# A change to a kernel

A Trainium2 kernel in raw Bass. Each change is traced through the code before it is run; then its result is given, and at the end why.

## The inputs

The reference program's inputs, by name, type and shape:

~~~text
L0_attn_a_x: float32 [32, 256, 128]
L0_attn_a_mu_x: float32 [128]
L0_attn_a_W_x1: float32 [128, 160]
L0_attn_a_W_x2: float32 [128, 5, 32]
L0_attn_a_x_bias: float32 [5, 128]
L0_attn_a_W_r: float32 [128, 64]
L0_attn_a_W_w1: float32 [128, 64]
L0_attn_a_W_w2: float32 [64, 64]
L0_attn_a_b_w2: float32 [64]
L0_attn_a_W_k: float32 [128, 64]
L0_attn_a_W_v: float32 [128, 128]
L0_attn_a_W_g: float32 [128, 128]
L0_attn_a_u: float32 [16, 4]
L0_attn_a_gn_w: float32 [128]
L0_attn_a_gn_b: float32 [128]
L0_attn_a_W_o: float32 [128, 128]
L0_attn_b_wq: float32 [128, 128]
L0_attn_b_bq: float32 [128]
L0_attn_b_wk: float32 [128, 128]
L0_attn_b_bk: float32 [128]
L0_attn_b_wv: float32 [128, 128]
L0_attn_b_bv: float32 [128]
L0_attn_b_wg: float32 [128, 128]
L0_attn_b_bg: float32 [128]
L0_attn_b_wo: float32 [128, 128]
L0_attn_b_bo: float32 [128]
L0_attn_b_wd: float32 [16, 128]
L0_attn_b_bd: float32 [16]
L0_attn_b_gamma: float32 [128]
L0_attn_b_beta: float32 [128]
L0_ffn_router_w: float32 [8, 128]
L0_ffn_w1: float32 [8, 128, 512]
L0_ffn_b1: float32 [8, 512]
L0_ffn_w2: float32 [8, 512, 128]
L0_ffn_b2: float32 [8, 128]
L1_attn_a_A: float32 [128, 128]
L1_attn_a_B_w: float32 [128, 128]
L1_attn_a_C_w: float32 [128, 128]
L1_attn_a_D: float32 [128]
L1_attn_b_Wr: float32 [1024, 128]
L1_attn_b_br: float32 [1024]
L1_attn_b_Wk: float32 [1024, 128]
L1_attn_b_bk: float32 [1024]
L1_attn_b_Wv: float32 [1024, 128]
L1_attn_b_bv: float32 [1024]
L1_attn_b_Wo: float32 [128, 1024]
L1_attn_b_bo: float32 [128]
L1_attn_b_time_decay: float32 [1024]
L1_attn_b_U: float32 [1024]
L1_ffn_w1: float32 [128, 512]
L1_ffn_b1: float32 [512]
L1_ffn_w2: float32 [512, 128]
L1_ffn_b2: float32 [128]
~~~

## The kernel

This version passes the check below. Parts that the changes do not touch are left out, as marked.

~~~python
import concourse.bass as bass
from concourse import mybir
from contextlib import ExitStack
import numpy as np
F32 = mybir.dt.float32
F16 = mybir.dt.float16
BF16 = mybir.dt.bfloat16
U32 = mybir.dt.uint32
ALU = mybir.AluOpType
ACT = mybir.ActivationFunctionType
AX = mybir.AxisListType
P = 128
D = 128
T = 256
B = 32
TOK = B * T
TILES = TOK // P
GT = 4
NG = TILES // GT
GW = GT * P
LN_EPS = 1e-5
class Core:
    pass
def open_core(nc, ctx):
    k = Core()
    k.nc = nc
    k.sb = lambda name, shape, dt=F32: ctx.enter_context(nc.sbuf_tensor(name, shape, dt))
    k.X = k.sb("X", [P, TILES + 2 * GT, D])
    k.ident = k.sb("ident", [P, P])
    k.neg_half = k.sb("neg_half", [P, GT])
    k.stats = k.sb("stats", [P, GT, 6])
    k.mean = k.sb("mean", [P, GT])
    k.diff = k.sb("diff", [P, GT])
    k.dev = k.sb("dev", [P, GT])
    k.vareps = k.sb("vareps", [P, GT])
    k.rstd = k.sb("rstd", [P, GT])
# ... lines 37 to 47 stand in the diff
    nc.vector.scalar_tensor_tensor(out=k.dev[:], in0=dev_e, scalar=D * LN_EPS, in1=dev_o, op0=ALU.add, op1=ALU.add).then_inc(s["ln_tick"], 1)
    nc.vector.tensor_tensor(k.mean[:], mean_e, mean_o, ALU.add).then_inc(s["ln_tick"], 1)
    dve.wait_ge(s["ln_tick"], base + GT + 1)
    nc.vector.scalar_tensor_tensor(out=k.diff[:], in0=k.diff[:], scalar=D / 4, in1=k.diff[:], op0=ALU.mult, op1=ALU.mult).then_inc(s["ln_tick"], 1)
    dve.wait_ge(s["ln_tick"], base + GT + 4)
    nc.vector.tensor_tensor(k.dev[:], k.dev[:], k.diff[:], ALU.add).then_inc(s["ln_tick"], 1)
    nc.vector.tensor_scalar(k.mean[:], k.mean[:], 0.5, None, ALU.mult).then_inc(s["ln_tick"], 1)
    dve.wait_ge(s["ln_tick"], base + GT + 5)
    nc.vector.tensor_scalar(k.vareps[:], k.dev[:], 1.0 / D, None, ALU.mult).then_inc(s["ln_tick"], 1)
# ... lines 57 to 63 stand in the diff
    pool.wait_ge(s["ln_tick"], g * LN_TICKS + GT + 7)
    k.nc.gpsimd.tensor_tensor(k.rstd[:], k.vareps[:], k.neg_half[:], ALU.pow).then_inc(s["ln_rstd"], 1)
def at_least(eng, sem, v):
    if not (isinstance(v, int) and v <= 0):
        eng.wait_ge(sem, v)
def sems(nc, ctx, stage, names):
    named = {n: ctx.enter_context(nc.semaphore(stage + n)) for n in names.split()}
    def zero():
        with nc.Block() as block:
            @block.gpsimd
            def _(pool):
                runs = []
                for n in sorted(h.num for h in named.values()):
                    if runs and runs[-1].stop == n:
                        runs[-1] = range(runs[-1].start, n + 1)
# ... lines 79 to 82 left out
    ctx.callback(zero)
    return named
def stage_load(nc, k, x, x_in, loads):
    with ExitStack() as ctx:
        s = sems(nc, ctx, "ld_", "x w zero ident")
        block = ctx.enter_context(nc.Block())
        xg = x.rearrange("b (h p) d -> p (b h) d", p=P)
        n = TILES // 4
        half = len(loads) // 2
        @block.sync
        def _(sp):
            nc.sync.dma_start(k.X[:, 0:n, :], xg[:, 0:n, :]).then_inc(s["x"], 16)
            for dst, src in loads[:half]:
                nc.sync.dma_start(dst, src).then_inc(s["w"], 16)
            for q in range(1, 4):
                nc.sync.dma_start(k.X[:, q * n:(q + 1) * n, :], xg[:, q * n:(q + 1) * n, :]).then_inc(x_in, 16)
            sp.wait_ge(s["w"], 16 * len(loads))
            sp.wait_ge(s["x"], 16)
        @block.scalar
        def _(act):
            for dst, src in loads[half:]:
                nc.scalar.dma_start(dst, src).then_inc(s["w"], 16)
        @block.gpsimd
        def _(pool):
            nc.gpsimd.memset(k.X[:, TILES:TILES + 2 * GT, :], 0.0)
            nc.gpsimd.memset(k.neg_half[:], -0.5)
            nc.gpsimd.memset(k.ident[:], 0.0).then_inc(s["zero"], 1)
            pool.wait_ge(s["zero"], 1)
            nc.gpsimd.affine_select(out=k.ident[:], in_=k.ident[:], compare_op=ALU.not_equal, fill=1.0,
                                    base=0, pattern=[[-1, P]], channel_multiplier=1).then_inc(s["ident"], 1)
            pool.wait_ge(s["ident"], 1)
def stage_ffn(nc, k, tag, w1, b1, w2, b2rep, out=None):
    HID = w1.shape[1]
    NJ = HID // P
    with ExitStack() as ctx:
        s = sems(nc, ctx, tag, "ln_tick ln_rstd turned xT_ready up_done gelu_done down_done bias_done res_done stored")
        ps = lambda name, shape: ctx.enter_context(nc.psum_tensor(tag + name, shape, F32))
        turn = ps("turn", [P, 2, GW])
        hid = ps("hid", [P, NJ, GW])
        y = ps("y", [P, 2, GW])
        xT = ctx.enter_context(nc.sbuf_tensor(tag + "xT", [P, 2, GW], F32))
        hT = ctx.enter_context(nc.sbuf_tensor(tag + "hT", [P, NJ, GW], F32))
        block = ctx.enter_context(nc.Block())
        if out is not None:
# ... lines 127 to 129 left out
            def _(sp):
                for a, b in PARTS:
                    sp.wait_ge(s["res_done"], b)
                    nc.sync.dma_start(og[:, a * GT:b * GT, :], k.X[:, a * GT:b * GT, :]).then_inc(s["stored"], 16)
                sp.wait_ge(s["stored"], 16 * len(PARTS))
        @block.vector
        def _(dve):
            def ln(g, slot, wait):
                def xn_free():
                    if wait:
                        dve.wait_ge(s["turned"], g - 1)
                layernorm_dve(k, s, dve, g, slot, xn_free)
            def residual(g, slot):
                dve.wait_ge(s["down_done"], g + 1)
                dve.wait_ge(s["bias_done"], g + 1)
                xg = k.X[:, bass.ds(g * GT, GT), :].rearrange("p a b -> p (a b)")
                nc.vector.tensor_tensor(xg, y[:, slot, :], xg, ALU.add).then_inc(s["res_done"], 1)
            ln(0, 0, False)
            ln(1, 1, False)
            for u in range(2):
                ln(u + 2, u, True)
# ... lines 151 to 156 left out
            dve.wait_ge(s["res_done"], NG)
        @block.gpsimd
        def _(pool):
            layernorm_pool(k, s, pool, 0)
            layernorm_pool(k, s, pool, 1)
            def one(g):
                layernorm_pool(k, s, pool, g + 2)
                pool.wait_ge(s["ln_tick"], (g + 1) * LN_TICKS)
                xg = k.X[:, bass.ds(g * GT, GT), :]
                nc.gpsimd.tensor_tensor(xg, xg, b2rep[:, None, :].to_broadcast([P, GT, D]), ALU.add).then_inc(s["bias_done"], 1)
# ... lines 167 to 169 left out
        def _(pe):
            def turn_in(g, slot, wait):
                pe.wait_ge(s["ln_tick"], (g + 1) * LN_TICKS)
                if wait:
                    pe.wait_ge(s["xT_ready"], g - 1)
                for i in range(GT):
                    m = nc.tensor.transpose(turn[:, slot, i * P:(i + 1) * P], k.xn[:, slot, i, :], k.ident[:])
                m.then_inc(s["turned"], 1)
            def up(g, slot, wait):
                pe.wait_ge(s["xT_ready"], g + 1)
# ... lines 180 to 184 left out
            def down(g, slot, wait):
                if wait:
                    pe.wait_ge(s["res_done"], g - 1)
                for j in range(NJ):
                    pe.wait_ge(s["gelu_done"], g * NJ + j + 1)
                    for i in range(GT):
                        m = nc.tensor.matmul(y[:, slot, i * P:(i + 1) * P], lhsT=hT[:, j, i * P:(i + 1) * P],
                                             rhs=w2[:, j, :], start=(j == 0 and i == 0), stop=(j == NJ - 1),
                                             skip_group_check=True)
# ... lines 194 to 208 left out
        def _(act):
            def evac(g, slot, wait):
                act.wait_ge(s["turned"], g + 1)
                if wait:
                    act.wait_ge(s["up_done"], (g - 1) * NJ)
                nc.scalar.copy(xT[:, slot, :], turn[:, slot, :]).then_inc(s["xT_ready"], 1)
# ... lines 215 to 233 left out
HK = HA * KD
def stage_rwkv(nc, k, tag, w, x_in):
    with ExitStack() as ctx:
        s = sems(nc, ctx, tag, "pre ln_tick ln_rstd turned xT_ready delta_done xm_done low_done low_out mus_done dm_done xi_done xk_done "
                 "tw_done tw_out rk_done rk_out w_done ew_done dec_done v_done kv_done gate_done th_done gg_done "
                 "scan_done q_done rs_done oc_done sq_done var_done ln_done y0_done norm z_done y_done res_done zero")
        ps = lambda name, shape: ctx.enter_context(nc.psum_tensor(tag + name, shape, F32))
        sb = lambda name, shape, dt=F32: ctx.enter_context(nc.sbuf_tensor(tag + name, shape, dt))
        bank = ps("bank", [P, 6, GW])
        vp = ps("vp", [P, 2, 2, T])
        xT = sb("xT", [P, 2, T + 1])
# ... lines 245 to 253 left out
        S = sb("S", [P, VD, T + 1])
# ... lines 255 to 268 left out
        BANK = {"turn": 0, "gate": 2, "var": 3, "low0": 1, "low1": 0, "m0": 4, "m1": 2, "m2": 3, "m3": 1, "m4": 0,
# ... lines 270 to 272 left out
        at = {n: bank[:, b, :] for n, b in BANK.items()}
        block = ctx.enter_context(nc.Block())
        @block.vector
        def _(dve):
# ... lines 277 to 280 left out
            def ln(p, slot, wait):
                def xn_free():
                    if wait:
                        dve.wait_ge(s["turned"], p - 1)
                layernorm_dve(k, s, dve, p, slot, xn_free)
# ... lines 286 to 305 left out
            def outer(p, slot):
# ... lines 307 to 331 left out
            def finish(p, slot, later):
# ... lines 333 to 346 left out
                if later:
                    dve.wait_ge(s["y_done"], p)
                nc.vector.tensor_tensor(z[:], nt[:, 0, :], gg[:, slot, :], ALU.mult).then_inc(s["z_done"], 1)
                dve.wait_ge(s["z_done"], p + 1)
            def residual(p):
                dve.wait_ge(s["y_done"], p + 1)
                xg = k.X[:, bass.ds(p * GT, GT), :].rearrange("p a b -> p (a b)")
                nc.vector.tensor_tensor(xg, at["y"], xg, ALU.add).then_inc(s["res_done"], 1)
# ... lines 355 to 367 left out
            dve.wait_ge(s["zero"], 1)
# ... lines 369 to 381 left out
            dve.wait_ge(s["res_done"], NG)
        @block.gpsimd
        def _(pool):
            nc.gpsimd.memset(S[:, :, 0:1], 0.0)
            nc.gpsimd.memset(xT[:, :, 0:1], 0.0).then_inc(s["zero"], 1)
            def shift(p, later):
                pool.wait_ge(s["xT_ready"], p + 1)
# ... lines 389 to 418 left out
        def _(pe):
            def turn_in(p, slot):
                pe.wait_ge(s["ln_tick"], (p + 1) * LN_TICKS)
                for i in range(GT):
                    mm = nc.tensor.transpose(at["turn"][:, i * P:(i + 1) * P], k.xn[:, slot, i, :], k.ident[:])
                mm.then_inc(s["turned"], 1)
# ... lines 425 to 466 left out
            def heads(p):
                at_least(pe, s["res_done"], p)
                for v in range(4):
                    pe.wait_ge(s["rs_done"], 4 * p + v + 1)
                    for a in range(2):
                        for b in range(2):
                            half = slice(b * HK, (b + 1) * HK)
# ... lines 474 to 479 left out
            def out(p):
                pe.wait_ge(s["z_done"], p + 1)
                for i in range(GT):
                    mm = nc.tensor.matmul(at["y"][:, i * P:(i + 1) * P], lhsT=z[:, i * P:(i + 1) * P], rhs=w["a_wo"][:],
                                          start=True, stop=True)
                mm.then_inc(s["y_done"], 1)
# ... lines 486 to 524 left out
        def _(act):
            act.wait_ge(s["pre"], 3)
            act.wait_ge(s["zero"], 1)
            def evac(p, later):
                act.wait_ge(s["turned"], p + 1)
                if later:
                    act.wait_ge(s["xk_done"], 2 * p)
                    act.wait_ge(s["xi_done"], 3 * p)
                nc.scalar.copy(x, seq(at["turn"])).then_inc(s["xT_ready"], 1)
# ... lines 534 to 578 left out
HG = 4
# ... lines 580 to 592 left out
def retention_project(nc, k, tag, w, scr, VO, XM):
    with ExitStack() as ctx:
# ... lines 595 to 597 left out
        ps = lambda name, shape: ctx.enter_context(nc.psum_tensor(tag + name, shape, F32))
        sb = lambda name, shape, dt=F32: ctx.enter_context(nc.sbuf_tensor(tag + name, shape, dt))
        turn = ps("turn", [P, GW])
# ... lines 601 to 603 left out
        xT = sb("xT", [P, 2, GW])
# ... lines 605 to 614 left out
        block = ctx.enter_context(nc.Block())
        @block.vector
        def _(dve):
            def ln(g, slot, wait, between=None):
                def xn_free():
                    if between:
                        between()
                    if wait:
                        dve.wait_ge(s["turned"], g - 1)
                layernorm_dve(k, s, dve, g, slot, xn_free)
# ... lines 625 to 669 left out
        def _(act):
            def evac(g, slot, wait):
                act.wait_ge(s["turned"], g + 1)
                if wait:
                    act.wait_ge(s["v_done"], g - 1)
                    act.wait_ge(s["sum_done"], g - 1)
                nc.scalar.copy(xT[:, slot, :], turn[:]).then_inc(s["xT_ready"], 1)
# ... lines 677 to 700 left out
        def _(pe):
            def turn_in(g, slot):
                pe.wait_ge(s["ln_tick"], (g + 1) * LN_TICKS)
                at_least(pe, s["xT_ready"], g)
                for i in range(GT):
                    m = nc.tensor.transpose(turn[:, i * P:(i + 1) * P], k.xn[:, slot, i, :], k.ident[:])
                m.then_inc(s["turned"], 1)
# ... lines 708 to 730 left out
        def _(sp):
            def store(g, slot):
                at = bass.ds(g * GW, GW)
# ... lines 734 to 744 left out
def retention_decay(nc, k, tag, w, scr, XM, LD):
    with ExitStack() as ctx:
        s = sems(nc, ctx, tag, "pre mm th e ld ldd back parts r_out")
        BL = B * HB // P
        ps = ctx.enter_context(nc.psum_tensor(tag + "ps", [HB, B], F32))
        sb = lambda name, shape, dt=F32: ctx.enter_context(nc.sbuf_tensor(tag + name, shape, dt))
# ... lines 751 to 757 left out
        block = ctx.enter_context(nc.Block())
        @block.tensor
        def _(pe):
            nc.tensor.matmul(ps[:], lhsT=w["c_wd"][:], rhs=XM[:], start=True, stop=True).then_inc(s["mm"], 1)
        @block.scalar
        def _(act):
            act.wait_ge(s["pre"], 2)
            act.wait_ge(s["mm"], 1)
            nc.scalar.activation(t[:], ps[:], ACT.Tanh, scale=0.5 / T, bias=hb[:, 0:1]).then_inc(s["th"], 1)
            act.wait_ge(s["th"], 1)
            nc.scalar.activation(t[:], t[:], ACT.Exp, scale=-4 * LN2, bias=ec[:, 0:1]).then_inc(s["e"], 1)
            act.wait_ge(s["e"], 1)
            nc.scalar.preload_act_table_set("natural_log_exp_and_others")
            nc.scalar.activation(t[:], t[:], ACT.Ln, scale=-1.0, bias=1.0).then_inc(s["ld"], 1)
# ... lines 772 to 798 left out
def retention_attend(nc, k, tag, w, scr, VO, LD):
    with ExitStack() as ctx:
# ... lines 801 to 803 left out
        ps = lambda name, shape: ctx.enter_context(nc.psum_tensor(tag + name, shape, F32))
        sb = lambda name, shape, dt=F32: ctx.enter_context(nc.sbuf_tensor(tag + name, shape, dt))
# ... lines 806 to 816 left out
        E = sb("E", [P, 8, 4, P])
# ... lines 818 to 820 left out
        rec = sb("rec", [P, HG, HG])
        O = sb("O", [P, 2, HB, HD])
        LEAD = 3
        block = ctx.enter_context(nc.Block())
        def load_ka(sp, i, u):
            b = i * 2 + u
            at_least(sp, s["a_done"], HB * (b - 1))
            at = bass.ds(b * T, T)
# ... lines 829 to 1018 left out
        def _(act):
# ... lines 1020 to 1023 left out
            def evac(b, g):
                act.wait_ge(s["pv_done"], HG * b + g + 1)
                if g == 0:
                    at_least(act, s["t_done"], 2 * b)
                nc.scalar.copy(pvs[:, g, :], pv[:, g % 2, 0:T]).then_inc(s["ev_done"], 1)
            def place(b):
                act.wait_ge(s["o_done"], b + 1)
                act.wait_ge(s["vs_done"], b + 1)
                nc.scalar.copy(VO[:, bass.ds(b * 2, 2), :], misc[:, 1:3, :]).then_inc(s["vo_done"], 1)
# ... lines 1033 to 1058 left out
        def _(pool):
# ... lines 1060 to 1064 left out
            def iteration(i, u, last=False):
                b = i * 2 + u
                for h in range(HB):
# ... lines 1068 to 1071 left out
                    diag = E[:, h % 8, 0:4:3, :]
# ... lines 1073 to 1081 left out
def retention_finish(nc, k, tag, w, scr, VO):
    with ExitStack() as ctx:
        s = sems(nc, ctx, tag, "st mv mm dm sqd var ve rst ab gin0 gin1 za_done zb_done z_done y_done bias_done res_done nh")
        gin = (s["gin0"], s["gin1"])
        ps = lambda name, shape: ctx.enter_context(nc.psum_tensor(tag + name, shape, F32))
        sb = lambda name, shape, dt=F32: ctx.enter_context(nc.sbuf_tensor(tag + name, shape, dt))
# ... lines 1088 to 1101 left out
        block = ctx.enter_context(nc.Block())
# ... lines 1103 to 1119 left out
            def out(g, slot):
                pe.wait_ge(s["z_done"], g + 1)
                at_least(pe, s["res_done"], g - 1)
                for i in range(GT):
                    m = nc.tensor.matmul(y[:, slot, i * P:(i + 1) * P], lhsT=z[:, 2, i * P:(i + 1) * P], rhs=w["c_wo"][:],
                                         start=True, stop=True, skip_group_check=True)
                m.then_inc(s["y_done"], 1)
# ... lines 1127 to 1132 left out
        def _(dve):
# ... lines 1134 to 1164 left out
            def residual(g, slot):
                dve.wait_ge(s["y_done"], g + 1)
                dve.wait_ge(s["bias_done"], g + 1)
                xg = k.X[:, bass.ds(g * GT, GT), :].rearrange("p a b -> p (a b)")
                nc.vector.tensor_tensor(xg, y[:, slot, :], xg, ALU.add).then_inc(s["res_done"], 1)
# ... lines 1170 to 1183 left out
        def _(pool):
# ... lines 1185 to 1189 left out
            def one(g):
                xg = k.X[:, bass.ds(g * GT, GT), :]
# ... lines 1192 to 1203 left out
def stage_wkv(nc, k, tag, w):
# ... lines 1205 to 1211 left out
    UN = 2 * NCC * 2
    N = NG * UN
    with ExitStack() as ctx:
# ... lines 1215 to 1218 left out
        ps = lambda name, shape: ctx.enter_context(nc.psum_tensor(tag + name, shape, F32))
        sb = lambda name, shape, dt=F32: ctx.enter_context(nc.sbuf_tensor(tag + name, shape, dt))
# ... lines 1221 to 1227 left out
        xT = sb("xT", [P, 2, T + 1])
# ... lines 1229 to 1237 left out
        at_ = sb("at", [P, 4, GW])
        lnd = sb("lnd", [P, 2, GW])
        y0 = sb("y0", [P, 2, GW])
        rec = sb("rec", [P, 2, GW])
# ... lines 1242 to 1253 left out
        block = ctx.enter_context(nc.Block())
        seq = lambda ap: ap.rearrange("p (b t) -> p b t", b=2)
        place = lambda m: ((m % UN) // 4, (m % UN) // 2 % 2, m % 2)
        @block.sync
        def _(sp):
            sp.wait_ge(s["pre_v"], 6)
            for dst, row in ((ubk[:], 1), (decay[0:3, :], 0), (decay[3:6, :], 2), (brr[:], 3), (bvr[:], 4)):
                nc.sync.dma_start(dst, terms[row:row + 1, :, :]).then_inc(s["pre_dma"], 16)
            sp.wait_ge(s["pre_dma"], 80)
        @block.vector
        def _(dve):
# ... lines 1265 to 1279 left out
            def ln(g, slot, wait, between=None):
                def xn_free():
                    if between:
                        between()
                    if wait:
                        dve.wait_ge(s["turned"], g - 1)
                layernorm_dve(k, s, dve, g, slot, xn_free)
# ... lines 1287 to 1303 left out
            def products(n, m):
                q = m % NE4
                dve.wait_ge(s["v_done"], n + 1)
                dve.wait_ge(s["clip_done"], n + 1)
                at_least(dve, s["ca_done"], n - 1)
                nc.vector.tensor_tensor(ev[:, m % 2, :], vp[:], ee[:, q, 0, :], ALU.mult).then_inc(s["ev_done"], 1)
                nc.vector.tensor_tensor(euv[:, m % 2, :], vp[:], ee[:, q, 1, :], ALU.mult).then_inc(s["euv_done"], 1)
# ... lines 1311 to 1334 left out
            def residual(g):
                dve.wait_ge(s["y_done"], (g + 1) * UN)
                dve.wait_ge(s["bias_done"], g + 1)
                xg = k.X[:, bass.ds(g * GT, GT), :]
                nc.vector.tensor_tensor(xg, y[:], xg, ALU.add).then_inc(s["res_done"], 1)
# ... lines 1340 to 1375 left out
        def _(pool):
# ... lines 1377 to 1394 left out
            def group(g, first):
                for m in range(UN):
# ... lines 1397 to 1399 left out
                    if m == 3:
                        pool.wait_ge(s["ln_tick"], (g + 1) * LN_TICKS)
                        xg = k.X[:, bass.ds(g * GT, GT), :]
# ... lines 1403 to 1411 left out
        def _(pe):
            pe.wait_ge(s["pre_v"], 9)
            pe.wait_ge(s["pre_dma"], 80)
            def turn_in(g, slot):
                pe.wait_ge(s["ln_tick"], (g + 1) * LN_TICKS)
                for i in range(GT):
                    mm = nc.tensor.transpose(gt[:, i * P:(i + 1) * P], k.xn[:, slot, i, :], k.ident[:])
                mm.then_inc(s["turned"], 1)
# ... lines 1420 to 1506 left out
        def _(act):
            act.wait_ge(s["pre_p"], 1)
            def evac(g, wait):
                act.wait_ge(s["turned"], g + 1)
                if wait:
                    act.wait_ge(s["mixed"], 6 * g)
                nc.scalar.copy(xT[:, :, 1:T + 1], seq(gt[:])).then_inc(s["act_tick"], 1)
                for i, n in enumerate("rkv"):
                    mm = nc.scalar.activation(part[:, i, :, 0:T - 1], seq(gt[:])[:, :, 1:T], ACT.Copy, scale=1.0 - EPS[n])
                mm.then_inc(s["xT_ready"], 1)
# ... lines 1517 to 1541 left out
            def back(n, m):
                act.wait_ge(s["tr_done"], n + 1)
                at_least(act, s["y_done"], n - 1)
                turned = gt[:].rearrange("p (c t) -> p c t", c=GT)
# ... lines 1546 to 1579 left out
NE = 8
CAP = 2 * T // NE + 1
ROUNDS = -(-CAP // 8)
NJH = 4
QB = 4
NQ = B // QB
SL = NE * CAP
NCH = 5
# ... lines 1588 to 1590 left out
def stage_route(nc, k, tag, w, xn_d, val_d, idx_d):
    with ExitStack() as ctx:
        s = sems(nc, ctx, tag, "ln_tick ln_rstd xn_done turned xT_ready logits stored0 stored1 soft exp_done rows work top0 top1 out")
        ps = lambda name, shape: ctx.enter_context(nc.psum_tensor(tag + name, shape, F32))
        sb = lambda name, shape, dt=F32: ctx.enter_context(nc.sbuf_tensor(tag + name, shape, dt))
        turn = ps("turn", [P, 2, GW])
        lg = ps("lg", [P, TILES, NE])
        rows = ps("rows", [P, 2, T])
        xT = sb("xT", [P, 2, GW])
# ... lines 1600 to 1611 left out
        mean = sb("mean", [P, 2, GT])
        vareps = sb("vareps", [P, 2, GT])
        rstd = sb("rstd", [P, 2, GT])
        block = ctx.enter_context(nc.Block())
# ... lines 1616 to 1631 left out
        def _(dve):
# ... lines 1633 to 1639 left out
                nc.vector.tensor_tensor(k.diff[:], mean_e, mean_o, ALU.subtract).then_inc(s["ln_tick"], 1)
                nc.vector.scalar_tensor_tensor(out=k.dev[:], in0=dev_e, scalar=D * LN_EPS, in1=dev_o, op0=ALU.add, op1=ALU.add)\
                    .then_inc(s["ln_tick"], 1)
                nc.vector.tensor_tensor(mean[:, u, :], mean_e, mean_o, ALU.add).then_inc(s["ln_tick"], 1)
# ... lines 1644 to 1647 left out
                nc.vector.tensor_tensor(k.dev[:], k.dev[:], k.diff[:], ALU.add).then_inc(s["ln_tick"], 1)
                nc.vector.tensor_scalar(mean[:, u, :], mean[:, u, :], 0.5, None, ALU.mult).then_inc(s["ln_tick"], 1)
                dve.wait_ge(s["ln_tick"], g * MOMENTS + GT + 5)
                nc.vector.tensor_scalar(vareps[:, u, :], k.dev[:], 1.0 / D, None, ALU.mult).then_inc(s["ln_tick"], 1)
# ... lines 1652 to 1670 left out
            nc.vector.tensor_reduce(mx[:], lg[:], AX.X, ALU.max).then_inc(s["soft"], 1)
# ... lines 1672 to 1674 left out
            nc.vector.tensor_reduce(sm[:], ex[:], AX.X, ALU.add).then_inc(s["soft"], 1)
# ... lines 1676 to 1701 left out
        def _(pool):
            with pool.Fori(0, NG // 2) as i:
                for u in range(2):
                    g = i * 2 + u
                    pool.wait_ge(s["ln_tick"], (g + 1) * MOMENTS)
                    nc.gpsimd.tensor_tensor(rstd[:, u, :], vareps[:, u, :], k.neg_half[:], ALU.pow).then_inc(s["ln_rstd"], 1)
        @block.tensor
        def _(pe):
            def turn_in(g, slot, wait):
                pe.wait_ge(s["xn_done"], (g + 1) * GT)
                if wait:
                    pe.wait_ge(s["xT_ready"], g - 1)
                for i in range(GT):
                    mm = nc.tensor.transpose(turn[:, slot, i * P:(i + 1) * P], k.xn[:, slot, i, :], k.ident[:])
                mm.then_inc(s["turned"], 1)
            def logits(g, slot):
                pe.wait_ge(s["xT_ready"], g + 1)
# ... lines 1719 to 1738 left out
        def _(act):
            def evac(g, slot, wait):
                act.wait_ge(s["turned"], g + 1)
                if wait:
                    act.wait_ge(s["logits"], g - 1)
                nc.scalar.copy(xT[:, slot, :], turn[:, slot, :]).then_inc(s["xT_ready"], 1)
# ... lines 1745 to 1751 left out
def stage_experts(nc, k, tag, w, xn_d, val_d, idx_d):
    with ExitStack() as ctx:
        s = sems(nc, ctx, tag, "const slots cols_ps cols high low stage0 stage1 onehot misc misc_free up_done gelu_done "
                 "down_done y_done sel_done")
        ps = lambda name, shape: ctx.enter_context(nc.psum_tensor(tag + name, shape, F32))
        sb = lambda name, shape, dt=F32: ctx.enter_context(nc.sbuf_tensor(tag + name, shape, dt))
# ... lines 1758 to 1762 left out
        both = sb("both", [B, 2, SL])
# ... lines 1764 to 1769 left out
        xg = sb("xg", [P, 2, NE, QB, CAP])
# ... lines 1771 to 1774 left out
        stage = (s["stage0"], s["stage1"])
        block = ctx.enter_context(nc.Block())
# ... lines 1777 to 1782 left out
        def _(sp):
            def load(q, slot, wait):
# ... lines 1785 to 1788 left out
                nc.sync.dma_start(xs[:, slot, :, :], xn_d[bass.ds(q * 2 * QB, 2 * QB), :, :].rearrange("a p d -> p a d"))\
                    .then_inc(stage[slot], 16)
                nc.sync.dma_start(ir[:, slot, :, :].rearrange("p b s -> p (b s)"),
                                  idx_d[bass.ds(q * QB * NE, QB * NE), :].rearrange("r c -> (r c)").partition_broadcast(P))\
                    .then_inc(stage[slot], 16)
# ... lines 1794 to 1802 left out
            for u in range(2):
                sp.wait_ge(stage[u], 32 * (NQ // 2))
# ... lines 1805 to 1819 left out
        def _(dve):
            dve.wait_ge(s["const"], 2)
            def onehot(q, slot, b):
                if b == 0:
                    dve.wait_ge(stage[slot], 16 * (q - slot) + 32)
# ... lines 1825 to 1834 left out
            def y_out(q, e):
                dve.wait_ge(s["down_done"], q * NE + e + 1)
                nc.vector.tensor_scalar(yT[:, :, e, :], yp[:, e % 2, 0:QW].rearrange("p (b c) -> p b c", b=QB),
                                        w["m_b2"][:, e:e + 1], None, ALU.add).then_inc(s["y_done"], 1)
            def select(q, n):
                b, c = n // NCH, n % NCH
                nc.vector.tensor_scalar(sel[:, b, c, :], steps[0:CH, :], cols[:, 1, c, bass.ds(q * QB + b, 1)],
                                        cols[:, 0, c, bass.ds(q * QB + b, 1)], ALU.is_equal, ALU.mult).then_inc(s["sel_done"], 1)
            def tail(q, number):
                for i, (kind, b, part) in enumerate(tail_order):
                    bank = (8 + i) % 4
                    dve.wait_ge(s["misc"], number + i + 1)
                    if kind == "t":
                        c0, c1 = split[part]
                        nc.vector.tensor_copy(ys[:, b % 2, c0:c1, :].rearrange("p c d -> p (c d)"),
                                              misc[0:CH, bank, 0:(c1 - c0) * D]).then_inc(s["misc_free"], 1)
                    else:
                        xb = k.X[:, bass.ds((q * QB + b) * 2, 2), :].rearrange("p a d -> p (a d)")
                        nc.vector.tensor_tensor(xb, misc[:, bank, 0:2 * D], xb, ALU.add).then_inc(s["misc_free"], 1)
# ... lines 1854 to 1883 left out
        def _(pe):
# ... lines 1885 to 1897 left out
            def up(q, slot, e, j, later):
# ... lines 1899 to 1903 left out
                nc.tensor.matmul(hid[:, c % 2, 0:QW], lhsT=w["m_w1"][:, e, j * P:(j + 1) * P],
                                 rhs=xg[:, slot, e, :, :].rearrange("p b c -> p (b c)"), start=True, stop=True)\
                    .then_inc(s["up_done"], 1)
            def down(q, e, j, later):
                pe.wait_ge(s["gelu_done"], q * NE * NJH + e * NJH + j + 1)
                if j == 0 and (later or e >= 2):
                    pe.wait_ge(s["y_done"], q * NE + e - 1)
# ... lines 1911 to 1914 left out
            def quad(q, u, first, last):
# ... lines 1916 to 1918 left out
                for e in range(NE):
                    if not last:
# ... lines 1921 to 1925 left out
                pe.wait_ge(s["y_done"], (q + 1) * NE)
                number = number if last else number + 8
                for i, (kind, b, part) in enumerate(tail_order):
                    bank = (8 + i) % 4
                    pe.wait_ge(s["misc_free"], number + i - 3)
                    if kind == "t":
                        c0, c1 = split[part]
                        for c in range(c0, c1):
                            mm = nc.tensor.transpose(misc[0:CH, bank, (c - c0) * D:(c - c0 + 1) * D],
                                                     yT[:, b, :, :].rearrange("p e c -> p (e c)")[:, c * CH:(c + 1) * CH], k.ident[:])
                    else:
                        at = max(n for n, (kk, bb, _) in enumerate(tail_order) if kk == "t" and bb == b)
                        pe.wait_ge(s["misc_free"], number + at + 1)
                        pe.wait_ge(s["sel_done"], (q * QB + b + 1) * NCH)
                        for h in range(2):
                            for c in range(NCH):
                                mm = nc.tensor.matmul(misc[:, bank, h * D:(h + 1) * D], lhsT=sel[:, b, c, h * P:(h + 1) * P],
# ... lines 1943 to 1947 left out
            for i in range(2):
                for c in range(NCH):
                    at = (i * NCH + c) * B
                    mm = nc.tensor.transpose(yp[0:CH, 0, at:at + B], both[:, i, c * CH:(c + 1) * CH], k.ident[0:B, 0:B])
# ... lines 1952 to 1961 left out
        def _(act):
            def high_part(q, slot):
                act.wait_ge(stage[slot], 16 * (q - slot) + 32)
                nc.scalar.copy(xh[:, slot], xs[:, slot]).then_inc(s["high"], 1)
            def quad(q, u, first, last):
                for e in range(NE):
                    if e == 1 and not last:
# ... lines 1969 to 1972 left out
                        if j == 0 and (not first or e >= 2):
                            act.wait_ge(s["down_done"], q * NE + e - 1)
                        nc.scalar.activation(hT[:, e % 2, j, :], hid[:, c % 2, 0:QW], ACT.Gelu,
                                             bias=w["m_b1"][:, c:c + 1]).then_inc(s["gelu_done"], 1)
            high_part(0, 0)
            high_part(1, 1)
            quad(0, 0, True, False)
            quad(1, 1, False, False)
            with act.Fori(1, NQ // 2 - 1) as i:
                for u in range(2):
                    quad(i * 2 + u, u, False, False)
            quad(NQ - 2, 0, False, True)
            quad(NQ - 1, 1, False, True)
def stage_moe(nc, k, tag, w, xn_d, val_d, idx_d):
    stage_route(nc, k, tag + "r_", w, xn_d, val_d, idx_d)
# ... lines 1988 to 2182 stand in the diff
    rows = lambda w: c(w.reshape(-1, P, w.shape[-1]).transpose(1, 0, 2))
    o = {"x": a["L0_attn_a_x"]}
    o["f_w1"] = a["L1_ffn_w1"]
    o["f_b1"] = col(a["L1_ffn_b1"])
    o["f_w2"] = rows(a["L1_ffn_w2"])
    o["f_b2"] = c(np.broadcast_to(a["L1_ffn_b2"], (P, D)))
    for n, src in (("wr", "Wr"), ("wk", "Wk"), ("wv", "Wv")):
        o["b_" + n] = c(a["L1_attn_b_" + src].T)
    o["b_wo"] = rows(c(a["L1_attn_b_Wo"].T))
    td, u, br, bk, bv = (a["L1_attn_b_" + n] for n in ("time_decay", "U", "br", "bk", "bv"))
    o["b_vec"] = c(np.stack([td, u, u, br, bv]))
    o["b_add"] = c(np.stack([np.zeros_like(bk), bk, np.zeros_like(bk), np.zeros_like(bk), np.zeros_like(bk)]))
    o["b_sgn"] = np.array([[-1.0], [1.0], [-1.0], [1.0], [1.0]], np.float32)
    at = np.arange(P)
    o["b_tri"] = ((at[:, None] < at[None, :]) | (at[None, :] == 0)).astype(np.float32)
    o["b_mask"] = np.stack([at > 0, at >= 0], axis=1).astype(np.float32)
    time = np.stack([at, np.where(at == 0, T - 1, P - 1 + at)])
    o["b_left"] = c(np.stack([T - 1 - time] * 3 + [np.ones_like(time)] * 3).astype(np.float32))
    o["b_bo"] = c(np.broadcast_to(a["L1_attn_b_bo"], (P, D)))
# ... lines 2202 to 2204 left out
    o["m_w2"] = c(a["L0_ffn_w2"].reshape(NE, NJH, P, D).transpose(2, 0, 1, 3))
    o["m_b2"] = c(a["L0_ffn_b2"].T)
    o["r_a"] = c(a["L1_attn_a_A"].T)
    o["r_b"] = c(a["L1_attn_a_B_w"].T)
    o["r_c"] = c(a["L1_attn_a_C_w"].T)
    o["r_d"] = col(a["L1_attn_a_D"])
    o["a_mux"] = col(a["L0_attn_a_mu_x"])
    o["a_wx1"] = a["L0_attn_a_W_x1"]
    LR = a["L0_attn_a_W_x2"].shape[2]
    wx2 = np.zeros((P, 5, D), np.float32)
    for i in range(5):
        at = LR * min(i, 3)
        wx2[at:at + LR, i, :] = a["L0_attn_a_W_x2"][:, i, :].T
# ... lines 2218 to 2224 left out
    o["a_wv"] = c(np.repeat(a["L0_attn_a_W_v"].reshape(D, HA, VD).transpose(0, 2, 1), KD, axis=2))
# ... lines 2226 to 2248 left out
    for n in ("wv", "wg", "wo", "wd"):
        o["c_" + n] = c(a["L0_attn_b_" + n].T)
    for n in ("bv", "bo"):
        o["c_" + n] = c(np.broadcast_to(a["L0_attn_b_" + n], (P, D)))
    for n in ("bg", "gamma", "beta"):
        o["c_" + n] = col(a["L0_attn_b_" + n])
# ... lines 2255 to 2278 left out
        def _(sp):
            for dst, src in loads:
                nc.sync.dma_start(dst, src).then_inc(s[name], 16)
# ... lines 2282 to 2284 left out
        def _(sp):
            sp.wait_ge(s[name], 16 * len(loads))
def hybrid_program(nc, args, out):
    with ExitStack() as top:
# ... lines 2289 to 2294 left out
        arrived = sems(nc, top, "in_", "x m c r b")
# ... lines 2296 to 2336 left out
~~~

## The check

Each version is built for the chip and then run in the instruction-level simulator with its race detector on. The run must end, and the outputs must be finite and agree with the reference within bounds. A version can fail by a data race, a semaphore race, a deadlock, NaN or inf, wrong values, a read of memory that it has not written, or a refusal by the build. The simulator fills memory that was never written with NaN and refuses most reads of bytes that still belong to an earlier tile.

## Change 1, to the kernel above

~~~diff
--- before.py
+++ after.py
@@ -37,11 +37,12 @@
     k.xn = k.sb("xn", [P, 2, GT, D])
     return k
 LN_TICKS = 2 * GT + 7
-def layernorm_dve(k, s, dve, g, slot, xn_free):
+def layernorm_dve(k, s, dve, g, slot, xn_free, tile=None):
     nc = k.nc
     base = g * LN_TICKS
+    tile = tile or (lambda i: g * GT + i)
     for i in range(GT):
-        nc.vector.bn_stats(k.stats[:, i, :], k.X[:, g * GT + i, :]).then_inc(s["ln_tick"], 1)
+        nc.vector.bn_stats(k.stats[:, i, :], k.X[:, tile(i), :]).then_inc(s["ln_tick"], 1)
     dve.wait_ge(s["ln_tick"], base + GT)
     mean_e, dev_e, mean_o, dev_o = (k.stats[:, :, j] for j in (1, 2, 4, 5))
     nc.vector.tensor_tensor(k.diff[:], mean_e, mean_o, ALU.subtract).then_inc(s["ln_tick"], 1)
@@ -57,7 +58,7 @@
     xn_free()
     dve.wait_ge(s["ln_rstd"], g + 1)
     for i in range(GT):
-        nc.vector.tensor_scalar(k.xn[:, slot, i, :], k.X[:, g * GT + i, :], k.mean[:, i:i + 1],
+        nc.vector.tensor_scalar(k.xn[:, slot, i, :], k.X[:, tile(i), :], k.mean[:, i:i + 1],
                                 k.rstd[:, i:i + 1], ALU.subtract, ALU.mult).then_inc(s["ln_tick"], 1)
     dve.wait_ge(s["ln_tick"], base + LN_TICKS)
 def layernorm_pool(k, s, pool, g):
@@ -1988,195 +1989,125 @@
     stage_experts(nc, k, tag + "x_", w, xn_d, val_d, idx_d)
 def stage_rnn(nc, k, tag, w):
     CK = GW // B
-    with ExitStack() as outer:
-        osb = lambda name, shape, dt=F32: outer.enter_context(nc.sbuf_tensor(tag + name, shape, dt))
-        bx = osb("bx", [P, T, B])
-        H = osb("H", [P, B, T])
-        with ExitStack() as ctx:
-            s = sems(nc, ctx, tag + "p_", "ln_tick ln_rstd diag turned xT_ready bx_done bx_out dx_done res_done")
-            ps = lambda name, shape: ctx.enter_context(nc.psum_tensor(tag + name, shape, F32))
-            turn = ps("turn", [P, 2, GW])
-            bxp = ps("bxp", [P, 2, GW])
-            dx = ps("dx", [P, 2, GW])
-            xT = ctx.enter_context(nc.sbuf_tensor(tag + "xT", [P, 2, GW], F32))
-            diag = ctx.enter_context(nc.sbuf_tensor(tag + "diag", [P, P], F32))
-            block = ctx.enter_context(nc.Block())
-            @block.vector
-            def _(dve):
-                nc.vector.tensor_scalar(diag[:], k.ident[:], w["r_d"][:, 0:1], None, ALU.mult).then_inc(s["diag"], 1)
-                def ln(g, slot, wait, between=None):
-                    def xn_free():
-                        if between:
-                            between()
-                        if wait:
-                            dve.wait_ge(s["turned"], g - 1)
-                    layernorm_dve(k, s, dve, g, slot, xn_free)
-                def residual(g, slot):
-                    dve.wait_ge(s["dx_done"], g + 1)
-                    xg = k.X[:, bass.ds(g * GT, GT), :].rearrange("p a b -> p (a b)")
-                    nc.vector.tensor_tensor(xg, dx[:, slot, :], xg, ALU.add).then_inc(s["res_done"], 1)
-                ln(0, 0, False)
-                ln(1, 1, False)
-                for u in range(2):
-                    ln(u + 2, u, True, lambda: residual(u, u))
-                with dve.Fori(1, NG // 2) as i:
-                    for u in range(2):
-                        g = i * 2 + u
-                        ln(g + 2, u, True, lambda: residual(g, u))
-                dve.wait_ge(s["res_done"], NG)
-            @block.gpsimd
-            def _(pool):
-                with pool.Fori(0, NG + 2) as g:
-                    layernorm_pool(k, s, pool, g)
-            @block.tensor
-            def _(pe):
-                pe.wait_ge(s["diag"], 1)
-                def turn_in(g, slot, wait):
-                    pe.wait_ge(s["ln_tick"], (g + 1) * LN_TICKS)
-                    if wait:
-                        pe.wait_ge(s["xT_ready"], g - 1)
-                    for i in range(GT):
-                        mm = nc.tensor.transpose(turn[:, slot, i * P:(i + 1) * P], k.xn[:, slot, i, :], k.ident[:])
-                    mm.then_inc(s["turned"], 1)
-                def products(g, slot, wait):
-                    pe.wait_ge(s["xT_ready"], g + 1)
-                    if wait:
-                        pe.wait_ge(s["bx_out"], g - 1)
-                    nc.tensor.matmul(bxp[:, slot, :], lhsT=w["r_b"][:], rhs=xT[:, slot, :], start=True, stop=True)\
-                        .then_inc(s["bx_done"], 1)
-                    if wait:
-                        pe.wait_ge(s["res_done"], g - 1)
-                    for i in range(GT):
-                        mm = nc.tensor.matmul(dx[:, slot, i * P:(i + 1) * P], lhsT=xT[:, slot, i * P:(i + 1) * P],
-                                              rhs=diag[:], start=True, stop=True)
-                    mm.then_inc(s["dx_done"], 1)
-                turn_in(0, 0, False)
-                products(0, 0, False)
-                turn_in(1, 1, False)
-                products(1, 1, False)
-                turn_in(2, 0, True)
-                with pe.Fori(1, NG // 2) as i:
-                    for u in range(2):
-                        g = i * 2 + u
-                        products(g, u, True)
-                        turn_in(g + 1, 1 - u, True)
-            @block.scalar
-            def _(act):
-                def evac(g, slot, wait):
-                    act.wait_ge(s["turned"], g + 1)
-                    if wait:
-                        act.wait_ge(s["dx_done"], g - 1)
-                    nc.scalar.copy(xT[:, slot, :], turn[:, slot, :]).then_inc(s["xT_ready"], 1)
-                def bx_out(g, slot):
-                    act.wait_ge(s["bx_done"], g + 1)
-                    nc.scalar.copy(bx[:, :, bass.ds(g * 2, 2)].rearrange("p t b -> p b t"),
-                                   bxp[:, slot, :].rearrange("p (b t) -> p b t", b=2)).then_inc(s["bx_out"], 1)
-                evac(0, 0, False)
-                bx_out(0, 0)
-                evac(1, 1, False)
-                bx_out(1, 1)
-                evac(2, 0, True)
-                with act.Fori(1, NG // 2) as i:
-                    for u in range(2):
-                        g = i * 2 + u
-                        bx_out(g, u)
-                        evac(g + 1, 1 - u, True)
-                act.wait_ge(s["bx_out"], NG)
-        with ExitStack() as ctx:
-            s = sems(nc, ctx, tag + "s_", "h_done p_done kept seeded")
-            rec = ctx.enter_context(nc.psum_tensor(tag + "rec", [P, 2, GW], F32))
-            ring = ctx.enter_context(nc.sbuf_tensor(tag + "ring", [P, 2, CK, B], F32))
-            block = ctx.enter_context(nc.Block())
-            SEEDS = 4
-            SW = GW // SEEDS
-            @block.gpsimd
-            def _(pool):
-                nc.gpsimd.memset(ring[:, 1, CK - 1, :], 0.0).then_inc(s["h_done"], 1)
-                def keep(c, slot):
-                    pool.wait_ge(s["h_done"], c * CK + CK + 1)
-                    nc.gpsimd.tensor_copy(H[:, :, bass.ds(c * CK, CK)].rearrange("p b t -> p t b"),
-                                          ring[:, slot, :, :]).then_inc(s["kept"], 1)
-                with pool.Fori(0, T // CK // 2) as i:
-                    for u in range(2):
-                        keep(i * 2 + u, u)
-                pool.wait_ge(s["kept"], T // CK)
-            @block.tensor
-            def _(pe):
-                def seed(c, slot, piece):
-                    mm = nc.tensor.matmul(rec[:, slot, piece * SW:(piece + 1) * SW], lhsT=k.ident[:],
-                                          rhs=bx[:, bass.ds(c * CK + piece * (CK // SEEDS), CK // SEEDS), :].rearrange("p t b -> p (t b)"),
-                                          start=(piece == 0), stop=False, skip_group_check=True)
-                    if piece == SEEDS - 1:
-                        mm.then_inc(s["seeded"], 1)
-                def chunk(c, slot, last):
-                    for t in range(CK):
-                        pe.wait_ge(s["h_done"], c * CK + t + 1)
-                        prev = ring[:, slot, t - 1, :] if t else ring[:, 1 - slot, CK - 1, :]
-                        nc.tensor.matmul(rec[:, slot, t * B:(t + 1) * B], lhsT=w["r_a"][:], rhs=prev,
-                                         start=False, stop=True, skip_group_check=True).then_inc(s["p_done"], 1)
-                        if not last and t % (CK // SEEDS) == 0:
-                            seed(c + 1, 1 - slot, t // (CK // SEEDS))
-                for piece in range(SEEDS):
-                    seed(0, 0, piece)
-                NC = T // CK
-                with pe.Fori(0, NC // 2 - 1) as i:
-                    for u in range(2):
-                        chunk(i * 2 + u, u, False)
-                chunk(NC - 2, 0, False)
-                chunk(NC - 1, 1, True)
-            @block.scalar
-            def _(act):
-                def chunk(c, slot, wait):
-                    if wait:
-                        act.wait_ge(s["kept"], c - 1)
-                    for t in range(CK):
-                        act.wait_ge(s["p_done"], c * CK + t + 1)
-                        nc.scalar.activation(ring[:, slot, t, :], rec[:, slot, t * B:(t + 1) * B], ACT.Tanh).then_inc(s["h_done"], 1)
-                chunk(0, 0, False)
-                chunk(1, 1, False)
-                with act.Fori(1, T // CK // 2) as i:
-                    for u in range(2):
-                        chunk(i * 2 + u, u, True)
-        with ExitStack() as ctx:
-            s = sems(nc, ctx, tag + "c_", "h_ready y_done res_done")
-            y = ctx.enter_context(nc.psum_tensor(tag + "y", [P, 2, GW], F32))
-            hs = ctx.enter_context(nc.sbuf_tensor(tag + "hs", [P, 2, GW], F32))
-            block = ctx.enter_context(nc.Block())
-            @block.scalar
-            def _(act):
-                def stage(g, slot, wait):
-                    if wait:
-                        act.wait_ge(s["y_done"], g - 1)
-                    nc.scalar.copy(hs[:, slot, :], H[:, bass.ds(g * 2, 2), :].rearrange("p b t -> p (b t)")).then_inc(s["h_ready"], 1)
-                stage(0, 0, False)
-                stage(1, 1, False)
-                with act.Fori(1, NG // 2) as i:
-                    for u in range(2):
-                        stage(i * 2 + u, u, True)
-            @block.tensor
-            def _(pe):
-                def product(g, slot, wait):
-                    pe.wait_ge(s["h_ready"], g + 1)
-                    if wait:
-                        pe.wait_ge(s["res_done"], g - 1)
-                    for i in range(GT):
-                        mm = nc.tensor.matmul(y[:, slot, i * P:(i + 1) * P], lhsT=hs[:, slot, i * P:(i + 1) * P],
-                                              rhs=w["r_c"][:], start=True, stop=True)
-                    mm.then_inc(s["y_done"], 1)
-                product(0, 0, False)
-                product(1, 1, False)
-                with pe.Fori(1, NG // 2) as i:
-                    for u in range(2):
-                        product(i * 2 + u, u, True)
-            @block.vector
-            def _(dve):
-                with dve.Fori(0, NG // 2) as i:
-                    for u in range(2):
-                        g = i * 2 + u
-                        dve.wait_ge(s["y_done"], g + 1)
-                        xg = k.X[:, bass.ds(g * GT, GT), :].rearrange("p a b -> p (a b)")
-                        nc.vector.tensor_tensor(xg, y[:, u, :], xg, ALU.add).then_inc(s["res_done"], 1)
-                dve.wait_ge(s["res_done"], NG)
+    NC = T // CK
+    HALF = NG // 2
+    with ExitStack() as ctx:
+        s = sems(nc, ctx, tag, "ln_tick ln_rstd diag zero turned xT_ready seeded p_done h_done kept y_done res_done")
+        ps = lambda name, shape: ctx.enter_context(nc.psum_tensor(tag + name, shape, F32))
+        sb = lambda name, shape: ctx.enter_context(nc.sbuf_tensor(tag + name, shape, F32))
+        turn = ps("turn", [P, 2, GT, P])
+        rec = ps("rec", [P, 2, GW])
+        y = ps("y", [P, 2, GT, D])
+        xT = sb("xT", [P, B, T])
+        H = sb("H", [P, B, T])
+        ring = sb("ring", [P, 2, CK, B])
+        diag = sb("diag", [P, P])
+        SEEDS = 4
+        SC = CK // SEEDS
+        block = ctx.enter_context(nc.Block())
+        place = lambda n: (n % HALF * GT, n // HALF)
+        @block.vector
+        def _(dve):
+            nc.vector.tensor_scalar(diag[:], k.ident[:], w["r_d"][:, 0:1], None, ALU.mult).then_inc(s["diag"], 1)
+            def ln(n):
+                b, h = place(n)
+                def xn_free():
+                    at_least(dve, s["turned"], 2 * (n - 1))
+                layernorm_dve(k, s, dve, n, n % 2, xn_free, lambda i: 2 * (b + i) + h)
+            def residual(n):
+                b, h = place(n)
+                dve.wait_ge(s["y_done"], n + 1)
+                xg = k.X[:, 2 * b + h:2 * (b + GT - 1) + h + 1:2, :]
+                nc.vector.tensor_tensor(xg, y[:, n % 2], xg, ALU.add).then_inc(s["res_done"], 1)
+            for n in range(NG):
+                ln(n)
+            for n in range(NG):
+                residual(n)
+            dve.wait_ge(s["res_done"], NG)
+        @block.gpsimd
+        def _(pool):
+            nc.gpsimd.memset(ring[:, 1, CK - 1, :], 0.0).then_inc(s["zero"], 1)
+            for n in range(NG):
+                layernorm_pool(k, s, pool, n)
+            for c in range(NC):
+                pool.wait_ge(s["h_done"], (c + 1) * CK)
+                nc.gpsimd.tensor_copy(H[:, :, c * CK:(c + 1) * CK].rearrange("p b t -> p t b"), ring[:, c % 2]).then_inc(s["kept"], 1)
+            pool.wait_ge(s["kept"], NC)
+        @block.tensor
+        def _(pe):
+            def turn_in(n, half):
+                pe.wait_ge(s["ln_tick"], (n + 1) * LN_TICKS)
+                at_least(pe, s["xT_ready"], 2 * (n - 1))
+                for i in (2 * half, 2 * half + 1):
+                    m = nc.tensor.transpose(turn[:, n % 2, i, :], k.xn[:, n % 2, i, :], k.ident[:])
+                m.then_inc(s["turned"], 1)
+            def seed(c, piece):
+                if c % HALF == 0 and piece == 0:
+                    pe.wait_ge(s["xT_ready"], 2 * HALF * (c // HALF + 1))
+                t = c * CK + piece * SC
+                m = nc.tensor.matmul(rec[:, c % 2, piece * SC * B:(piece + 1) * SC * B], lhsT=w["r_b"][:],
+                                     rhs=xT[:, :, t:t + SC].rearrange("p b t -> p t b"), start=(piece == 0), stop=False,
+                                     skip_group_check=True)
+                if piece == SEEDS - 1:
+                    m.then_inc(s["seeded"], 1)
+            def step(c, t):
+                n = c * CK + t
+                if n:
+                    pe.wait_ge(s["h_done"], n)
+                else:
+                    pe.wait_ge(s["zero"], 1)
+                prev = ring[:, c % 2, t - 1, :] if t else ring[:, 1 - c % 2, CK - 1, :]
+                nc.tensor.matmul(rec[:, c % 2, t * B:(t + 1) * B], lhsT=w["r_a"][:], rhs=prev, start=False, stop=True,
+                                 skip_group_check=True).then_inc(s["p_done"], 1)
+            def out(n, i):
+                b, h = place(n)
+                if i == 0:
+                    pe.wait_ge(s["kept"], (h + 1) * HALF)
+                    at_least(pe, s["res_done"], n - 1)
+                at = slice(h * P, (h + 1) * P)
+                nc.tensor.matmul(y[:, n % 2, i, :], lhsT=xT[:, b + i, at], rhs=diag[:], start=(i == 0), stop=False, skip_group_check=True)
+                m = nc.tensor.matmul(y[:, n % 2, i, :], lhsT=H[:, b + i, at], rhs=w["r_c"][:], start=False, stop=True, skip_group_check=True)
+                if i == GT - 1:
+                    m.then_inc(s["y_done"], 1)
+            pe.wait_ge(s["diag"], 1)
+            for n in range(HALF):
+                for half in range(2):
+                    turn_in(n, half)
+            for piece in range(SEEDS):
+                seed(0, piece)
+            for c in range(NC):
+                for t in range(CK):
+                    step(c, t)
+                    if c + 1 < NC and t % SC == 0:
+                        seed(c + 1, t // SC)
+                    if c < 4 and t in (6, 7, 13, 14):
+                        turn_in(HALF + 2 * c + t // 9, (6, 7, 13, 14).index(t) % 2)
+                    if c >= HALF and t in (6, 7, 9, 10):
+                        out(c - HALF, (6, 7, 9, 10).index(t))
+            for n in range(HALF, NG):
+                for i in range(GT):
+                    out(n, i)
+        @block.scalar
+        def _(act):
+            def evac(n, half):
+                b, h = place(n)
+                act.wait_ge(s["turned"], 2 * n + half + 1)
+                nc.scalar.copy(xT[:, b + 2 * half:b + 2 * half + 2, h * P:(h + 1) * P], turn[:, n % 2, 2 * half:2 * half + 2, :])\
+                    .then_inc(s["xT_ready"], 1)
+            def step(c, t):
+                n = c * CK + t
+                if t == 0:
+                    at_least(act, s["kept"], c - 1)
+                act.wait_ge(s["p_done"], n + 1)
+                nc.scalar.activation(ring[:, c % 2, t, :], rec[:, c % 2, t * B:(t + 1) * B], ACT.Tanh).then_inc(s["h_done"], 1)
+            for n in range(HALF):
+                for half in range(2):
+                    evac(n, half)
+            for c in range(NC):
+                for t in range(CK):
+                    step(c, t)
+                    if c < 4 and t in (7, 8, 14, 15):
+                        evac(HALF + 2 * c + t // 10, (7, 8, 14, 15).index(t) % 2)
 def lay_out(a):
     c = np.ascontiguousarray
     col = lambda v: c(v.reshape(-1, P).T)
~~~

### Trace

1. Hunks in the diff's order.
   - `layernorm_dve` gains `tile`, default `g * GT + i`. It indexes `k.X` in both `bn_stats` and the normalising `tensor_scalar`.
   - `stage_rnn` merges three blocks into one. PSUM: `turn`, `rec`, `y`, two banks each. SBUF: `xT` and `H` [P,32,256], `ring`, `diag`. Semaphores: `turned` and `xT_ready` now count halves of a group, and `seeded`, `p_done`, `h_done`, `kept`, `y_done`, `res_done` share the block. The buffer `bx` is gone.
   - Constants: CK = 512/32 = 16, NC = 256/16 = 16, NG = 16, HALF = 8, SC = 4.

2. The tile map. `place(n)` gives b = (n % 8)*4 and h = n // 8, and the tile is 2*(b+i)+h. For n=0 the tiles are 0,2,4,6 (first halves of batches 0..3). For n=8 they are 1,3,5,7, and for n=15 b=28, tiles 57,59,61,63. All 64 tiles are covered once. `2 * b + h:2 * (b + GT - 1) + h + 1:2` for n=15 is 57:64:2, four tiles. Other callers pass no `tile`, so `tile or (lambda ...)` keeps the old index.

3. Space. PSUM: `turn` 2 x 4 x 128 x 4 B = 4 KiB, `rec` 4 KiB, `y` 4 KiB, 12 of 16 KiB. SBUF: `xT` and `H` take 32 KiB each, where `bx` and `H` took 32 KiB each before, so growth is small. Each matmul output stays in one 2 KiB bank. The seed's operand `xT[:, :, t:t+4]` rearranged to `p t b` has 128 columns, and its order (t, b) matches the `rec` columns.

4. Layer-norm ticks. Four stats, then diff, dev, mean, squared diff, dev, mean, vareps give 11; four normalisations give 15 = LN_TICKS. The pool's `g * LN_TICKS + GT + 7` is base + 11. It therefore needs DVE to have reached the vareps of that very group.

5. `k.xn` slots. ln(n) reuses the slot of n-2 after `at_least(dve, s["turned"], 2 * (n - 1))`, which is the count after both halves of n-2. For n=2 that is 2, and for n=14 it is 26. The reuse is ordered.

6. `turn` slots across groups. turn_in(n) waits `xT_ready` >= 2*(n-1), both halves of n-2 evacuated. That closes the reuse between groups. Within a group, can half 1 meet the evacuation of half 0? `turn[:, n % 2]` is 4 x 128 x 4 = 2048 bytes, one bank. turn_in(0,0) raises `turned` to 1, evac(0,0) may then read columns 0..255, while turn_in(0,1) writes columns 256..511 with no wait on that read. The bytes are disjoint, but the Trainium skill's PSUM page says a TensorE write and a ScalarE read of one bank and quadrant in the same cycle collide, disjoint columns included. No printed line orders them. Whether the two streams meet, and whether the check judges by bank or by byte here, is not settled by the code; this stays open as a possible race.

7. Early progress. PE runs turn_in for n=0..7, ACT evacuates 16 halves, and `seed(0, 0)` waits `xT_ready` >= 2*8*1 = 16. These meet. `step(0,0)` waits `zero` 1, written by the pool's memset before its loop. In chunk 0, `turn_in(HALF + 2 * c + t // 9, ...)` gives n=8 at t=6,7 and n=9 at t=13,14; chunk 1 gives 10 and 11; chunk 2 gives 12 and 13; chunk 3 gives 14 and 15.
   - turn_in(8,0) needs `ln_tick` 135; ln(8) needs `turned` >= 14, already 16. turn_in(10,0) needs `xT_ready` >= 18, met by evac(8) at t=7,8 of chunk 0.

8. The recurrence accumulator. Seed piece 0 has `start=True`, clearing the bank's bits, and the other pieces then overwrite. `step(c, t)` adds with `start=False`. Seed(c+1) touches the other bank only after `step(c,0)` has waited `h_done` >= 16c, so ACT has read all of that bank's old columns. PE and ACT also alternate by `p_done` and `h_done` inside a bank.

9. The ring. ACT's `step(c,0)` does `at_least(act, s["kept"], c - 1)`: no wait at c=0 and 1, and `kept` >= 1 at c=2. Who raises `kept` to 1, and when? The pool's program is:
   `for n in range(NG): layernorm_pool(k, s, pool, n)`
   and only then
   `for c in range(NC): pool.wait_ge(s["h_done"], (c + 1) * CK)` with the copy that increments `kept`. So the first copy stands behind all sixteen layer-norm entries.

10. Where does the pool stand by then? The last entry waits `ln_tick` >= 15*15+11 = 236. DVE reaches that only after ln(14) has finished, at tick 225. Before its normalisation ln(14) waits `turned` >= 26, the second half of group 12. PE issues `turn_in(12, ...)` at c=2, t=6 and 7.

11. Can PE reach c=2, t=6? `step(2,0)` waits `h_done` >= 32, which chunks 0 and 1 provide. `step(2,1)` waits `h_done` >= 33, the increment of ACT's `step(2,0)`. ACT is held there by `kept` >= 1. The cycle closes:
   - ACT waits for the pool's first copy.
   - The pool waits for `ln_tick` 236.
   - DVE in ln(14) waits for `turned` 26.
   - PE waits for `h_done` 33 from ACT.

12. Is there another source for any link? Through chunk 1 PE has turned groups 0..11, so `turned` is 24. ln(13) needs 24 and finishes; ln(14) goes to tick 14*15+11 = 221 and stops at 26. The pool passes entry 14 and stops at 236. `kept` is incremented only by the pool's copy and `turned` only by PE. Each queue holds its later work behind its blocked wait, so no timing removes this cycle.

13. The rest, briefly. `out(n, i)` waits `kept` >= 8*(h+1) and `res_done` >= n-1 before writing `y`, and DVE reads `y` after `y_done`. In `out`, i=0 has `start=True`; the other columns overwrite first and then add. `seed(8, 0)` waits `xT_ready` 32, all halves. `residual` runs after every ln and adds to tiles already normalised. No further fault appears there.

14. Weighing. The wait cycle at chunk 2 follows from printed lines on every schedule. The shared `turn` bank in step 6 would be met earlier, but it touches disjoint bytes and depends on overlap and on how the check judges a bank. The forecast is a run that stops with ACT on `kept`, the pool on `ln_tick`, DVE on `turned` and PE on `h_done`, with the bank conflict as the second possibility.

Verdict before the run: it deadlocks (chance of passing: 3 in 100).

### Result

The version failed with a data race.

~~~text
PsumBankConflict: PSUM bank conflict (core 0): Activation READ(r_turn) and the earlier PE WRITE(r_turn) both use PSUM bank 0, partitions 0-31, and nothing orders them: the earlier instruction is PE instruction #7405 and engine Activation is only synchronized with PE instructions through #7403.
Prior Instruction I-15298 :  PE Matmult out=[dt.float32@r_turn_set+384:[[1024, 128], [1, 128]]] in=[dt.float32@ident_set:[[128, 128], [1, 128]], dt.float32@xn_set+384:[[1024, 128], [1, 128]]] start_tensor_calc=True stop_tensor_calc=True is_transpose=True tile_size=(128, 128) tile_position=(0, 0)  update:S[r_turned]++1
Current Instruction I-16156 : ACT TensorCopy wait:S[r_turned]>=1 out=[dt.float32@r_xT_set:[[8192, 128], [256, 2], [1, 128]]] in=[dt.float32@r_turn_set:[[1024, 128], [1, 256]]]  update:S[r_xT_ready]++1
~~~

## Trying a fix

Step 6 found the conflict: `evac(0, 0)`, waiting `r_turned` >= 1, against PE #7405 at column 384, ordered only through #7403. Each half needs its own bank, with reuse ordered by `xT_ready`. Steps 9 to 12 give a second fault: the pool's copies must be interleaved.

~~~diff
--- before.py
+++ after.py
@@ -2028,9 +2028,12 @@
         def _(pool):
             nc.gpsimd.memset(ring[:, 1, CK - 1, :], 0.0).then_inc(s["zero"], 1)
-            for n in range(NG):
+            for n in range(HALF + 4):
                 layernorm_pool(k, s, pool, n)
             for c in range(NC):
                 pool.wait_ge(s["h_done"], (c + 1) * CK)
                 nc.gpsimd.tensor_copy(H[:, :, c * CK:(c + 1) * CK].rearrange("p b t -> p t b"), ring[:, c % 2]).then_inc(s["kept"], 1)
+                if c < 2:
+                    for n in (HALF + 4 + 2 * c, HALF + 5 + 2 * c):
+                        layernorm_pool(k, s, pool, n)
             pool.wait_ge(s["kept"], NC)
         @block.tensor
@@ -2038,7 +2041,7 @@
             def turn_in(n, half):
                 pe.wait_ge(s["ln_tick"], (n + 1) * LN_TICKS)
-                at_least(pe, s["xT_ready"], 2 * (n - 1))
+                at_least(pe, s["xT_ready"], 2 * n + half - 1)
                 for i in (2 * half, 2 * half + 1):
-                    m = nc.tensor.transpose(turn[:, n % 2, i, :], k.xn[:, n % 2, i, :], k.ident[:])
+                    m = nc.tensor.transpose(turn[:, half, i, :], k.xn[:, n % 2, i, :], k.ident[:])
                 m.then_inc(s["turned"], 1)
             def seed(c, piece):
@@ -2093,5 +2096,5 @@
                 b, h = place(n)
                 act.wait_ge(s["turned"], 2 * n + half + 1)
-                nc.scalar.copy(xT[:, b + 2 * half:b + 2 * half + 2, h * P:(h + 1) * P], turn[:, n % 2, 2 * half:2 * half + 2, :])\
+                nc.scalar.copy(xT[:, b + 2 * half:b + 2 * half + 2, h * P:(h + 1) * P], turn[:, half, 2 * half:2 * half + 2, :])\
                     .then_inc(s["xT_ready"], 1)
             def step(c, t):
~~~

Half 0 and half 1 now use different banks, and 2n + half - 1 counts the evacuation of that half in group n-1. Pool entries 0 to 11 precede the first copy, 12 and 13 follow it, and 14 and 15 follow the second. Entry 11 needs only group 8 turned, in chunk 0; entry 15 needs group 12, in chunk 2, after `kept` 1. The main risk is a hidden race in the merged block. Chance of passing: 85 in 100.

The patched version passed the check.

The passing run, in the simulator and not on a chip, confirms the two repairs together; neither was tested alone. The patch cures the bank conflict and breaks the wait cycle. It gives up some lookahead: `turn_in(n, half)` now waits for `evac(n - 1, half)`, where the failing version waited for both halves of group n-2. Two of the four column blocks in each `turn` bank go unused. The try's "Each half needs its own bank" is too strict: with both halves in one bank, a wait that puts the write of one half after the evacuation of the other would order the pair too (not run).

## Why change 1 failed

The bank rule decides: the Trainium skill's PSUM page says that a TensorE write and a ScalarE read of one bank and quadrant collide, disjoint columns included. Before the change `turned` rose once per group, after all four transposes, so no evacuation began on a half-written bank.

A chip would be harmed where the two overlap: that page reports `PSUM_COLLISION` and wrong data (not run).

The second fault's rule is queue order: a wait ahead of the pool's copies blocks them all.

The trace in hindsight. Step 6 found the failing pair and then left it open: "Whether the two streams meet, and whether the check judges by bank or by byte here, is not settled by the code". The result settles the second doubt: the message judges by bank. It does not judge whether the streams overlap in time; it says "nothing orders them".

Step 14 noted that the conflict "would be met earlier" and still ranked it second. It lies before the recurrence, while the cycle of steps 9 to 12 needs chunk 2.

That cycle holds on recount, but the failing version stopped before it was reached. The patched version lacks it: the pool does twelve entries (`range(HALF + 4)`) and then two after each of the first two copies, so the copy giving `kept` 1 no longer waits for `ln_tick` 236.

To carry over. When a change signals a PSUM tile in parts so that another engine can read early, check that the write of one part and the read of another are ordered, or lie in different banks or different quadrants, since disjoint columns of one bank and quadrant still conflict. Rank such an unordered pair by how early it is met, ahead of a later certain deadlock.
